# A change to a kernel

A Trainium2 kernel in Tile. Each change is traced through the code before it is run; then its result is given, and at the end why.

## The inputs

From the reference program:

~~~python
kernel_name = 'mk_conv_preact_d4_conv_nchw128_c5f77c'
~~~

The reference program's inputs, by name, type and shape:

~~~text
x: float32 [8, 128, 56, 56]
L0_conv_W_qkv: float32 [128, 384]
L0_conv_b_qkv: float32 [384]
L0_conv_lepe_w: float32 [128, 1, 3, 3]
L0_conv_lepe_b: float32 [128]
L0_conv_W_o: float32 [128, 128]
L0_conv_b_o: float32 [128]
L1_conv_gamma: float32 [128]
L1_conv_beta: float32 [128]
L1_conv_w_in: float32 [256, 128]
L1_conv_b_in: float32 [256]
L1_conv_w_ih: float32 [512, 256]
L1_conv_b_ih: float32 [512]
L1_conv_w_hh: float32 [512, 512]
L1_conv_b_hh: float32 [512]
L1_conv_w_out: float32 [128, 512]
L1_conv_b_out: float32 [128]
L2_conv_w3: float32 [128, 128, 3, 3]
L2_conv_w1: float32 [128, 128]
L2_conv_b: float32 [128, 128]
L3_conv_w1: float32 [128, 128, 3, 3]
L3_conv_w2: float32 [128, 128, 3, 3]
L3_conv_gamma1: float32 [128]
L3_conv_beta1: float32 [128]
L3_conv_mean1: float32 [128]
L3_conv_var1: float32 [128]
L3_conv_gamma2: float32 [128]
L3_conv_beta2: float32 [128]
L3_conv_mean2: float32 [128]
L3_conv_var2: float32 [128]
~~~

## The kernel

This version passes the check below. Parts that the changes do not touch are left out, as marked.

~~~python
import itertools
from contextlib import ExitStack
import numpy as np
import concourse.bass as bass
import concourse.tile as tile
from concourse import mybir
from concourse._compat import with_exitstack
F32 = mybir.dt.float32
I32 = mybir.dt.int32
U32 = mybir.dt.uint32
AF = mybir.ActivationFunctionType
ALU = mybir.AluOpType
AX = mybir.AxisListType
PSUM = bass.MemoryType.PSUM
P = 128
B = 8
HW = 56
NPX = HW * HW
NW = 7
WS = 8
NWIN = NW * NW
# ... lines 22 to 28 stand in the diff
KI, KH = RIN // P, RH // P
PW = HW + 2
EPS = 1e-5
NCH = 28
TC = NPX // NCH
WARM = 64
CL = P // 4
SEAM = 4e-6
@with_exitstack
def conv_stack_kernel(ctx: ExitStack, tc: tile.TileContext, a: dict, out: bass.AP):
    nc = tc.nc
    const = ctx.enter_context(tc.tile_pool(name="const", bufs=1))
    xpool = ctx.enter_context(tc.tile_pool(name="x", bufs=1))
    small = ctx.enter_context(tc.tile_pool(name="small", bufs=2))
# ... lines 43 to 58 stand in the diff
    nc.vector.memset(eps, EPS)
    def inv_std(var, n, name):
        sd = small.tile([P, n], F32, name=f"sd_{name}", tag=f"sd{n}")
        nc.scalar.activation(sd, var, AF.Sqrt, bias=eps)
        r = small.tile([P, n], F32, name=f"r_{name}", tag=f"r{n}")
        nc.vector.reciprocal(r, sd)
        return sd, r
    def channel_stats(b, mv, name):
        st = small.tile([P, NBLK, 6], F32, name=f"st_{name}", tag="st")
        for i in range(NBLK):
            nc.vector.bn_stats(st[:, i, :], X[:, b, i * BLK : (i + 1) * BLK])
        nc.vector.bn_aggr(mv, st.rearrange("p i s -> p (i s)"))
    def group_stats(mean, var, n, psum, tag, name):
        pm = psum.tile([P, n], F32, name=f"pm_{name}", tag=tag)
        nc.tensor.matmul(pm, gavg, mean, start=True, stop=True)
        gm = small.tile([P, n], F32, name=f"gm_{name}", tag=f"gm{n}")
        nc.vector.tensor_copy(gm, pm)
        d = small.tile([P, n], F32, name=f"d_{name}", tag=f"d{n}")
        nc.vector.tensor_sub(d, mean, gm)
        e = small.tile([P, n], F32, name=f"e_{name}", tag=f"e{n}")
        nc.vector.tensor_mul(e, d, d)
        nc.vector.tensor_add(e, e, var)
        pv = psum.tile([P, n], F32, name=f"pv_{name}", tag=tag)
        nc.tensor.matmul(pv, gavg, e, start=True, stop=True)
        return gm, d, pv
    def group_norm(b, psum, tag, name, mv=None):
        if mv is None:
            mv = small.tile([P, 2], F32, name=f"mv_{name}", tag="mv")
            channel_stats(b, mv, name)
        gm, _, pv = group_stats(mv[:, 0:1], mv[:, 1:2], 1, psum, tag, name)
        _, r = inv_std(pv, 1, name)
# ... lines 90 to 130 stand in the diff
        nc.scalar.dma_start(m1, a["m1"])
        w1 = const.tile([P, P], F32, name="w1")
        nc.scalar.dma_start(w1, a["w1_t"])
        bmat = const.tile([P, P], F32, name="bmat")
        nc.scalar.dma_start(bmat, a["L2_conv_b"])
        bsum = const.tile([P, 1], F32, name="bsum")
        nc.vector.tensor_reduce(bsum, bmat, AX.X, ALU.add)
        nc.vector.tensor_mul(w1, w1, m1)
        def vec3(name):
            t = const.tile([P, 1], F32, name=f"v3_{name}", tag=f"v3_{name}")
            nc.scalar.dma_start(t, a["L3_conv_" + name].rearrange("(p o) -> p o", o=1))
            return t
        bn = []
        for n in ("1", "2"):
            ga, be, me, va = (vec3(x + n) for x in ("gamma", "beta", "mean", "var"))
            _, s = inv_std(va, 1, f"l3_{n}")
            sc = const.tile([P, 1], F32, name=f"bns{n}", tag=f"bns{n}")
            nc.vector.tensor_mul(sc, s, ga)
            sh = const.tile([P, 1], F32, name=f"bnh{n}", tag=f"bnh{n}")
# ... lines 150 to 240 stand in the diff
        ps_1 = pre.enter_context(tc.tile_pool(name="ps_1", bufs=1, space=PSUM))
        win_t = c1.tile([P, RIN], F32, name="win_t")
        nc.sync.dma_start(win_t, a["w_in_t"])
        wih = c1.tile([P, KI, RH], F32, name="wih")
        nc.sync.dma_start(wih, a["w_ih_t"].rearrange("(k p) h -> p k h", p=P))
        whh = c1.tile([P, KH, RH], F32, name="whh")
        nc.sync.dma_start(whh, a["w_hh_t"].rearrange("(k p) h -> p k h", p=P))
        wout = c1.tile([P, KH, P], F32, name="wout")
        nc.sync.dma_start(wout, a["w_out_t"].rearrange("(k p) o -> p k o", p=P))
        def vec(name, n):
            t = c1.tile([P, n], F32, name=f"v_{name}", tag=f"v_{name}")
# ... lines 252 to 258 left out
        for m in range(KI):
            pb = ps_1.tile([P, 1], F32, name=f"pbeta_{m}", tag="pa")
            nc.tensor.matmul(pb, win_t[:, m * P : (m + 1) * P], beta, start=True, stop=True)
            nc.vector.tensor_add(bine[:, m : m + 1], pb, bin_[:, m : m + 1])
        mv = c1.tile([P, B, 2], F32, name="mv1")
        for b in range(B):
            channel_stats(b, mv[:, b, :], f"l1_{b}")
        mean = c1.tile([P, B], F32, name="mean1")
        nc.vector.tensor_copy(mean, mv[:, :, 0])
        var = c1.tile([P, B], F32, name="var1")
        nc.vector.tensor_copy(var, mv[:, :, 1])
        gm, d, pv = group_stats(mean, var, B, ps_1, "pa", "l1")
        sd, r = inv_std(pv, B, "l1")
# ... lines 272 to 274 left out
        nc.vector.tensor_reduce(mu, t, AX.X, ALU.add)
        nc.vector.tensor_scalar(mu, mu, 1.0 / B, None, ALU.mult)
        nc.vector.tensor_scalar(t, t, mu, None, ALU.subtract)
# ... lines 278 to 283 left out
        nc.vector.tensor_reduce(vb, vr, AX.X, ALU.add)
        nc.vector.tensor_scalar(vb, vb, 1.0 / B, None, ALU.mult)
        _, rb = inv_std(vb, 1, "l1b")
        nc.vector.tensor_mul(rb, rb, gamma)
        scl = c1.tile([P, B], F32, name="scl")
        nc.vector.tensor_scalar(scl, r, rb, None, ALU.mult)
        ctr = c1.tile([P, B], F32, name="ctr")
        nc.vector.scalar_tensor_tensor(ctr, sd, mu, gm, ALU.mult, ALU.add)
        pre.close()
        fast = ExitStack()
        row = fast.enter_context(tc.tile_pool(name="row", bufs=2))
        ps_r = fast.enter_context(tc.tile_pool(name="ps_r", bufs=2, space=PSUM))
        ps_a = fast.enter_context(tc.tile_pool(name="ps_a", bufs=2, space=PSUM))
        Xc = X.rearrange("p b (c t) -> p t c b", t=TC)
        seam = row.tile([P, KH, NCH - 1, B], F32, name="seam", bufs=1)
        kept = dram.tile([WARM, P, KH, NCH, B], F32, name="kept")
# ... lines 300 to 303 left out
        def prepare(s):
            src = Xc[:, pixel(s) : pixel(s) + 2, :, :]
            xn = row.tile([P, 2, NCH, B], F32, name=f"xn_{s}", tag="xn")
            for t in range(2):
                nc.gpsimd.tensor_tensor(
                    xn[:, t], src[:, t],
                    ctr.rearrange("p (o b) -> p o b", o=1).broadcast_to((P, NCH, B)), ALU.subtract,
                )
                nc.gpsimd.tensor_tensor(
                    xn[:, t], xn[:, t],
                    scl.rearrange("p (o b) -> p o b", o=1).broadcast_to((P, NCH, B)), ALU.mult,
                )
            inp = row.tile([P, KI, 2, NCH, B], F32, name=f"inp_{s}", tag="inp")
            for m in range(KI):
                pi = ps_a.tile([P, 2, NCH, B], F32, name=f"pi_{s}_{m}", tag="pi")
                nc.tensor.matmul(pi, win_t[:, m * P : (m + 1) * P], xn, start=True, stop=True)
                th = row.tile([P, 2, NCH, B], F32, name=f"th_{s}_{m}", tag="th")
                nc.scalar.activation(th, pi, AF.Tanh, bias=bine[:, m : m + 1])
                nc.vector.scalar_tensor_tensor(
                    inp[:, m], pi, bine[:, m : m + 1], th, ALU.add, ALU.subtract,
                )
            return inp
        def recall(s):
            g = row.tile([P, KH, NCH, B], F32, name=f"g_{s}", tag="g", bufs=4)
            nc.sync.dma_start(g, kept[known(s)])
            return g
        def step(s, x, prev, hs, between=None):
            ps = [ps_r.tile([P, 2, NCH, B], F32, name=f"ps_{s}_{f}", tag=f"ps{f}") for f in range(2)]
            fresh = known(s) is None
            def mm(f, ks, h):
                for i in range(2):
                    m = 2 * f + i
                    for k in ks:
# ... lines 337 to 346 left out
            if s < WARM:
                g = row.tile([P, KH, NCH, B], F32, name=f"gk_{s}", tag="gk", bufs=4)
                for m in range(KH):
                    nc.vector.tensor_scalar(g[:, m], ps[m // 2][:, m % 2], bg[:, m : m + 1], None, ALU.add)
# ... lines 351 to 354 left out
            for f in range(2):
                if prev:
                    mm(f, (2, 3), True)
                if fresh:
                    for i in range(2):
                        m = 2 * f + i
                        nc.scalar.activation(hs[f][:, s % 2, i], ps[f][:, i], AF.Tanh, bias=bg[:, m : m + 1])
                else:
                    v = row.tile([P, 2, NCH, B], F32, name=f"v_{s}_{f}", tag=f"v{f}")
                    nc.vector.tensor_tensor(v, ps[f], x[:, 2 * f : 2 * f + 2], ALU.add)
                    nc.scalar.activation(hs[f][:, s % 2], v, AF.Tanh)
        def outputs(s, hs):
            dst = Xc[:, pixel(s) : pixel(s) + 2, :, :]
            po = ps_a.tile([P, 2, NCH, B], F32, name=f"po_{s}", tag="po")
            def part(ks):
                for k in ks:
                    nc.tensor.matmul(po, wout[:, k, :], hs[k // 2][:, :, k % 2], start=(k == 0), stop=(k == KH - 1))
            def end():
                part((2, 3))
                for t in range(2):
                    nc.vector.scalar_tensor_tensor(dst[:, t], po[:, t], bout, dst[:, t], ALU.add, ALU.add)
            return [lambda: part((0, 1)), end]
        with tc.manual_schedule(engines={mybir.EngineType.PE}):
            END = WARM + TC
            x, prev, todo = prepare(0), None, []
            for s in range(0, END, 2):
                hs = [row.tile([P, 2, 2, NCH, B], F32, name=f"hs{f}_{s}", tag=f"hs{f}", bufs=3) for f in range(2)]
                for t in range(2):
                    if known(s) is not None:
                        x = recall(s + t)
                    if todo:
                        todo.pop(0)()
                    step(s + t, x, hs if t else prev, hs)
                    if t == 0 and s + 2 < END and known(s + 2) is None:
                        nxt = prepare(s + 2)
                x, prev = nxt, hs
                if s >= WARM:
                    todo = outputs(s, hs)
                if s + 2 == WARM:
                    first = [row.tile([P, 2, 2, NCH, B], F32, name=f"first{f}", tag=f"hs{f}", bufs=3) for f in range(2)]
# ... lines 395 to 406 left out
        held = c1.tile([P, 1], F32, name="held")
        nc.vector.tensor_reduce(held, seam.rearrange("p k c b -> p (k c b)"), AX.X, ALU.min)
# ... lines 409 to 411 left out
        nc.tensor.matmul(pn, held, ones, start=True, stop=True)
# ... lines 413 to 415 left out
        flag = nc.values_load(broken[0:1, 0:1], min_val=0, max_val=1,
                              skip_runtime_bounds_check_because="the result of a comparison")
# ... lines 418 to 421 left out
    with ExitStack() as l2:
        c2 = l2.enter_context(tc.tile_pool(name="c2", bufs=1))
        ps_g = l2.enter_context(tc.tile_pool(name="ps_g", bufs=2, space=PSUM))
# ... lines 425 to 432 left out
        def normed(b, pad, name, mv=None):
            gm, r = group_norm(b, ps_g, "pg", name, mv)
# ... lines 435 to 445 left out
        def spread(b):
            pad = pads2[b % 2]
            normed(b, pad, f"l2_{b}")
            flat = pad.rearrange("p u v -> p (u v)")
# ... lines 450 to 458 left out
        def layer2(b):
            pad = pads2[b % 2]
            rows = g3.rearrange("p r (u v) -> p r u v", v=PW)
            for i in range(NBLK):
                cols = slice(i * BLK, (i + 1) * BLK)
# ... lines 464 to 504 left out
        for i in range(2):
            e = c3.tile([P, WS, PW], F32, name=f"edge{i}", tag=f"edge{i}")
            nc.gpsimd.memset(e[:, :, 0:PW:PW - 1], 0.0)
            edges.append(e)
        def column_sums(v, rows, img):
            d = [img[:, :, k : k + 2 * H2 - 1 : 2] for k in range(4)]
            nc.gpsimd.tensor_tensor(v[:, 0, rows, :], d[0], d[2], ALU.subtract)
            nc.vector.tensor_tensor(v[:, 1, rows, :], d[1], d[2], ALU.add)
            nc.vector.tensor_tensor(v[:, 2, rows, :], d[2], d[1], ALU.subtract)
            nc.gpsimd.tensor_tensor(v[:, 3, rows, :], d[1], d[3], ALU.subtract)
        def conv3(u, v, i, name):
            pc = ps_w.tile([P, 4, 256], F32, name=name, tag="pw")
            m = [pc[:, k, : WS * H2].rearrange("p (y x) -> p y x", x=H2) for k in range(4)]
            for k in (1, 2, 0, 3):
                for dy in range(3):
                    nc.tensor.matmul(
                        m[k], u[:, dy, k, :], v[:, k, i * WS + dy : i * WS + dy + WS, :],
                        start=(dy == 0), stop=(dy == 2),
                    )
            c = blk.tile([P, WS, H2], F32, name=f"c_{name}", tag="c")
            nc.scalar.copy(c, m[1])
            t = blk.tile([P, 2, WS, H2], F32, name=f"t_{name}", tag="t")
            nc.vector.tensor_tensor(t[:, 0], c, m[2], ALU.add)
            nc.vector.tensor_tensor(t[:, 1], c, m[2], ALU.subtract)
            y = blk.tile([P, WS, H2, 2], F32, name=f"y_{name}", tag="yy")
            nc.vector.tensor_tensor(y[:, :, :, 0], t[:, 0], m[0], ALU.add)
            nc.vector.tensor_tensor(y[:, :, :, 1], t[:, 1], m[3], ALU.subtract)
            return y.rearrange("p y x o -> p y (x o)")
        def prepare(b):
            end = {}
            mv = small.tile([P, 2], F32, name=f"mv3_{b}", tag="mv")
            def norm():
                gm, r = normed(b, pad3, f"l3_{b}", mv)
                sh = small.tile([P, 1], F32, name=f"sh_{b}", tag="sh")
                nc.vector.tensor_mul(sh, gm, r)
                nc.vector.tensor_sub(sh, bn[1][1], sh)
                end.update(r=r, sh=sh)
            half = HW // 2
            sums = lambda y: column_sums(va, slice(1 + y, 1 + y + half), pad3[:, 1 + y : 1 + y + half, :])
            stats = lambda: channel_stats(b, mv, f"l3_{b}")
            return end, [stats, norm, lambda: sums(0), lambda: sums(half)]
        def layer3(b, end):
            then, steps = prepare(b + 1) if b + 1 < B else (None, [])
            for i in range(NBLK):
                y = conv3(ua, va, i, f"pc3a_{b}_{i}")
                mid = edges[(b * NBLK + i) % len(edges)]
                nc.scalar.activation(mid[:, :, 1 : 1 + HW], y, AF.Relu, bias=bn[0][1], scale=bn[0][0])
                column_sums(vb, slice(1 + i * WS, 1 + (i + 1) * WS), mid)
                if i == NBLK - 2 and steps:
                    steps.pop(0)()
            for i in range(NBLK):
                cols = slice(i * BLK, (i + 1) * BLK)
                y = conv3(ub, vb, i, f"pc3b_{b}_{i}")
                u = blk.tile([P, WS, HW], F32, name=f"u_{b}_{i}", tag="u")
                nc.scalar.activation(u, y, AF.Identity, bias=end["sh"], scale=bn[1][0])
                u = u.rearrange("p u v -> p (u v)")
                nc.vector.scalar_tensor_tensor(u, X[:, b, cols], end["r"], u, ALU.mult, ALU.add)
                y = blk.tile([P, BLK], F32, name=f"y_{b}_{i}", tag="y")
                nc.vector.scalar_tensor_tensor(y, u, 0.0, X[:, b, cols], ALU.max, ALU.add)
                nc.sync.dma_start(out[b][:, cols], y)
                if steps:
                    steps.pop(0)()
            return then
        end, steps = prepare(0)
        for step in steps:
# ... lines 570 to 572 left out
def sequential_rnn(tc, a, X, c1, win_t, wih, whh, wout, bine, bg, bout, ctr, scl):
    nc = tc.nc
    with ExitStack() as st:
        seq = st.enter_context(tc.tile_pool(name="seq", bufs=1))
        row = st.enter_context(tc.tile_pool(name="seqrow", bufs=2))
        ps_r = st.enter_context(tc.tile_pool(name="sps_r", bufs=1, space=PSUM))
        ps_h = st.enter_context(tc.tile_pool(name="sps_h", bufs=1, space=PSUM))
        ps_a = st.enter_context(tc.tile_pool(name="sps_a", bufs=2, space=PSUM))
        _sequential_rnn(tc, a, X, seq, row, ps_r, ps_h, ps_a, win_t, wih, whh, wout, bine, bg, bout, ctr, scl)
def _sequential_rnn(tc, a, X, c1, row, ps_r, ps_h, ps_a, win_t, wih, whh, wout, bine, bg, bout, ctr, scl):
    nc = tc.nc
    xg = [c1.tile([P, HW, KH, B], F32, name=f"xg{i}", tag=f"xg{i}") for i in range(2)]
    hs = [
        [c1.tile([P, HW, 2, 32], F32, name=f"hs{i}{f}", tag=f"hs{i}{f}") for f in range(2)]
# ... lines 587 to 592 left out
    RB = HW * B
    uid = itertools.count()
    def gate_inputs(off, dst):
        u = next(uid)
        state = {}
        def norm():
            xn = row.tile([P, HW, B], F32, name=f"xn_{u}", tag="xn")
            view = xn.rearrange("p t b -> p b t")
            nc.gpsimd.tensor_tensor(
                view, X[:, :, bass.ds(off, HW)],
                ctr.rearrange("p (b o) -> p b o", o=1).broadcast_to((P, B, HW)), ALU.subtract,
            )
            nc.gpsimd.tensor_tensor(
                xn, xn, scl.rearrange("p (o b) -> p o b", o=1).broadcast_to((P, HW, B)), ALU.mult
            )
            state["xn"] = xn.rearrange("p t b -> p (t b)")
            state["inp"] = row.tile([P, KI, RB], F32, name=f"inp_{u}", tag="inp")
        def shrink(m):
            pi = ps_a.tile([P, RB], F32, name=f"pi_{u}_{m}", tag="pa")
            nc.tensor.matmul(pi, win_t[:, m * P : (m + 1) * P], state["xn"], start=True, stop=True)
            th = row.tile([P, RB], F32, name=f"th_{u}_{m}", tag="th")
            nc.scalar.activation(th, pi, AF.Tanh, bias=bine[:, m : m + 1])
            nc.vector.scalar_tensor_tensor(
                state["inp"][:, m, :], pi, bine[:, m : m + 1], th, ALU.add, ALU.subtract
            )
        def gate_mm(m, k):
            if k == 0:
                state[m] = ps_a.tile([P, HW, B], F32, name=f"pg_{u}_{m}", tag="pa")
# ... lines 621 to 625 left out
            if k == KI - 1:
                nc.scalar.activation(dst[:, :, m, :], state[m], AF.Identity, bias=bg[:, m : m + 1])
        steps = [norm] + [lambda m=m: shrink(m) for m in range(KI)]
        steps += [lambda m=m, k=k: gate_mm(m, k) for m in range(KH) for k in range(KI)]
        return steps
    def outputs(off, h):
        u = next(uid)
        state = {}
        def mm(k):
            if k == 0:
                state["po"] = ps_a.tile([P, HW, B], F32, name=f"po_{u}", tag="pa")
            nc.tensor.matmul(state["po"], wout[:, k, :], h[k // 2][:, :, k % 2, :B], start=(k == 0), stop=(k == KH - 1))
            if k == KH - 1:
                xr = X[:, :, bass.ds(off, HW)]
                nc.vector.scalar_tensor_tensor(
                    xr, state["po"].rearrange("p t b -> p b t"), bout, xr, ALU.add, ALU.add
                )
        return [lambda k=k: mm(k) for k in range(KH)]
    def recur(i, between):
        u = next(uid)
        todo = list(between)
        every = HW / max(1, len(todo))
        for t in range(HW):
            src, at = (hs[i], t - 1) if t else (hs[1 - i], HW - 1)
            pa = [ps_r.tile([P, RH // 2], F32, name=f"pa_{u}_{t}_{f}", tag=f"pa{f}") for f in range(2)]
            for f in range(2):
                for k in range(KH):
                    nc.tensor.matmul(
                        pa[f][32 * k : 32 * k + 32, :], src[k // 2][:, at, k % 2, :],
                        whh[:, k, f * (RH // 2) : (f + 1) * (RH // 2)], start=True, stop=True,
                    )
            for f in range(2):
                part = row.tile([P, RH // 2], F32, name=f"part_{u}_{t}_{f}", tag=f"part{f}")
                nc.vector.tensor_copy(part, pa[f])
                ph = ps_h.tile([P, 2, B], F32, name=f"ph_{u}_{t}_{f}", tag=f"ph{f}")
                for m in range(2):
                    nc.tensor.matmul(ph[:, m, :], part[:, m * P : (m + 1) * P], hsum, start=True, stop=True)
                g = row.tile([P, 2, B], F32, name=f"g_{u}_{t}_{f}", tag=f"g{f}")
                nc.vector.tensor_add(g, ph, xg[i][:, t, 2 * f : 2 * f + 2, :])
                nc.scalar.activation(hs[i][f][:, t, :, :B], g, AF.Tanh)
            while todo and (len(between) - len(todo)) * every <= t:
                todo.pop(0)()
        for step in todo:
            step()
    def row_pair(off, last):
        recur(0, gate_inputs(off + HW, xg[1]))
        recur(1, outputs(off, hs[0]) + ([] if last else gate_inputs(off + 2 * HW, xg[0])))
        for step in outputs(off + HW, hs[1]):
            step()
    for step in gate_inputs(0, xg[0]):
        step()
    npair = HW // 2
# ... lines 678 to 744 stand in the diff
    ch = np.arange(P)
    one = np.float32
# ... lines 747 to 755 stand in the diff
        "w_out_t": g["L1_conv_w_out"].T[:, ORDER],
        "w3_c": np.stack([w3[r, :, :, :, r, :] for r in range(4)]).transpose(3, 1, 2, 0, 4).reshape(3 * CL, 3, 4, CL),
        "w1_t": g["L2_conv_w1"].T[ORDER][:, ORDER],
        "w1c_t": conv(g["L3_conv_w1"]),
# ... lines 760 to 767 stand in the diff
    for name in ("b_qkv", "lepe_b"):
        a["L0_conv_" + name] = g["L0_conv_" + name]
    a["L0_conv_W_qkv"] = g["L0_conv_W_qkv"][ORDER]
    a["L0_conv_W_o"] = g["L0_conv_W_o"][:, ORDER]
    a["L0_conv_b_o"] = g["L0_conv_b_o"][ORDER]
    for name in ("b_in", "b_ih", "b_hh"):
        a["L1_conv_" + name] = g["L1_conv_" + name]
    for name in ("gamma", "beta", "b_out"):
        a["L1_conv_" + name] = g["L1_conv_" + name][ORDER]
    a["L2_conv_b"] = g["L2_conv_b"][ORDER]
# ... lines 778 to 780 left out
    return {k: np.ascontiguousarray(v) for k, v in a.items()}
def kernel(**inputs):
# ... lines 783 to 786 left out
    for name, v in _layouts(inputs).items():
        arrays[f"in_{name}_dram"] = v
        aps[name] = nc.dram_tensor(f"in_{name}_dram", v.shape, mybir.dt.from_np(v.dtype), kind="ExternalInput").ap()
# ... lines 790 to 793 left out
    y = r.results[0]["out_0_dram"].reshape(B, P, HW, HW)
    return y[:, np.argsort(ORDER)]
~~~

## The check

Each version is built for the chip and then run in the instruction-level simulator with its race detector on. The run must end, and the outputs must be finite and agree with the reference within bounds. A version can fail by a data race, a semaphore race, a deadlock, NaN or inf, wrong values, a read of memory that it has not written, or a refusal by the build. The simulator fills memory that was never written with NaN and refuses most reads of bytes that still belong to an earlier tile. Tile gives a tile its slot at its first write; tiles of one tag take their slots in the order in which the code first writes them, while other ready work may be reordered; a deadlock over slots is found when the kernel is built.

## Change 1, to the kernel above

~~~diff
--- before.py
+++ after.py
@@ -22,7 +22,6 @@
 WPX = WS * WS
 BLK = NW * WPX
 NBLK = NPX // BLK
-HEADS = 8
 TOPK = 4
 QSCALE = 128.0 ** -0.5
 RIN, RH = 256, 512
@@ -43,16 +42,13 @@
     dram = ctx.enter_context(tc.tile_pool(name="dram", bufs=1, space=bass.MemoryType.DRAM))
     X = xpool.tile([P, B, NPX], F32, name="X")
     xkeep = dram.tile([B, P, NPX], F32, name="xkeep")
-    def load_const(name, shape):
-        t = const.tile(shape, F32, name=f"c_{name}", tag=f"c_{name}")
+    def load_const(name, shape, pool=None):
+        t = (pool or const).tile(shape, F32, name=f"c_{name}", tag=f"c_{name}")
         nc.scalar.dma_start(t, a[name])
         return t
     for b in range(2):
         nc.sync.dma_start(X[:, b, :], a["x"][b])
-    ident = load_const("ident", [P, P])
     gavg = load_const("gavg", [P, P])
-    hmask = load_const("hmask", [P, HEADS])
-    pmask = load_const("pmask", [P, 2])
     for b in range(2, B):
         nc.sync.dma_start(X[:, b, :], a["x"][b])
     eps = const.tile([P, 1], F32, name="eps")
@@ -90,41 +86,44 @@
         return gm, r
     with ExitStack() as l0:
         c0 = l0.enter_context(tc.tile_pool(name="c0", bufs=1))
-        samp = l0.enter_context(tc.tile_pool(name="samp", bufs=1))
+        samp = l0.enter_context(tc.tile_pool(name="samp", bufs=2))
         strip = l0.enter_context(tc.tile_pool(name="strip", bufs=2))
         win = l0.enter_context(tc.tile_pool(name="win", bufs=2))
         ps_s = l0.enter_context(tc.tile_pool(name="ps_s", bufs=2, space=PSUM))
         ps_t = l0.enter_context(tc.tile_pool(name="ps_t", bufs=1, space=PSUM))
         ps_o = l0.enter_context(tc.tile_pool(name="ps_o", bufs=1, space=PSUM))
         ps_p = l0.enter_context(tc.tile_pool(name="ps_p", bufs=1, space=PSUM))
+        ident = load_const("ident", [P, P], c0)
+        hmask = load_const("hmask", [P, 4], c0)
+        own = load_const("own", [P, P], c0)
         wqkv = c0.tile([P, 3 * P], F32, name="wqkv")
         nc.scalar.dma_start(wqkv, a["L0_conv_W_qkv"])
         wo = c0.tile([P, P], F32, name="wo")
         nc.scalar.dma_start(wo, a["L0_conv_W_o"])
-        lw = c0.tile([P, 9], F32, name="lw")
-        nc.scalar.dma_start(lw, a["lepe_w"])
         bqkv = c0.tile([P, 3], F32, name="bqkv")
         nc.scalar.dma_start(bqkv, a["L0_conv_b_qkv"].rearrange("(c p) -> p c", p=P))
         bv_row = c0.tile([P, P], F32, name="bv_row")
         nc.scalar.dma_start(
             bv_row, a["L0_conv_b_qkv"][2 * P : 3 * P].rearrange("(o c) -> o c", o=1).broadcast_to((P, P))
         )
+        wlep = c0.tile([3 * CL, 3, 4, CL], F32, name="wlep")
+        nc.scalar.dma_start(wlep, a["lepe_d"])
         lb = c0.tile([P, 1], F32, name="lb")
         nc.scalar.dma_start(lb, a["L0_conv_lepe_b"].rearrange("(p o) -> p o", o=1))
         bo = c0.tile([P, 1], F32, name="bo")
         nc.scalar.dma_start(bo, a["L0_conv_b_o"].rearrange("(p o) -> p o", o=1))
         bqs = c0.tile([P, 1], F32, name="bqs")
         nc.vector.tensor_scalar(bqs, bqkv[:, 0:1], QSCALE, None, ALU.mult)
-        wl = c0.tile([P, 9, P], F32, name="wl")
-        for t in range(9):
-            nc.vector.tensor_scalar(wl[:, t, :], wo, lw[:, t : t + 1], None, ALU.mult)
-        pb = ps_p.tile([P, 1], F32, name="pb", tag="pp")
-        nc.tensor.matmul(pb, wo, lb, start=True, stop=True)
-        obias = c0.tile([P, 1], F32, name="obias")
-        nc.vector.tensor_add(obias, pb, bo)
-        vimg = c0.tile([P, PW, PW], F32, name="vimg")
-        nc.gpsimd.memset(vimg[:, 0:PW:PW - 1, :], 0.0)
-        nc.gpsimd.memset(vimg[:, :, 0:PW:PW - 1], 0.0)
+        vimg = [dram.tile([P, PW, PW], F32, name=f"vimg{i}", tag=f"vimg{i}") for i in range(2)]
+        vpix = [dram.tile([NWIN + 1, WPX, P], F32, name=f"vpix{i}", tag=f"vpix{i}") for i in range(2)]
+        zero = c0.tile([P, 2, PW], F32, name="zero")
+        nc.gpsimd.memset(zero, 0.0)
+        vrow = []
+        for i in range(2):
+            nc.sync.dma_start(vimg[i][:, 0:PW:PW - 1, :], zero)
+            t = c0.tile([P, WS, PW], F32, name=f"vrow{i}", tag=f"vrow{i}")
+            nc.gpsimd.memset(t[:, :, 0:PW:PW - 1], 0.0)
+            vrow.append(t)
         w3 = const.tile([3 * CL, 3, 4, CL], F32, name="w3")
         nc.scalar.dma_start(w3, a["w3_c"])
         m1 = const.tile([P, P], F32, name="m1")
@@ -150,91 +149,257 @@
             nc.vector.tensor_mul(sh, me, sc)
             nc.vector.tensor_sub(sh, be, sh)
             bn.append((sc, sh))
-        for b in range(B):
-            gm, r = group_norm(b, ps_p, "pp", f"l0_{b}")
-            xw = samp.tile([P, NWIN, WPX], F32, name=f"xw_{b}", tag="xw")
-            for i in range(NW):
+        xw = samp.tile([P, NWIN, WPX], F32, name="xw", bufs=1)
+        xwf = xw.rearrange("p w x -> p (w x)")
+        qs, ks, selrs, lepes, os_ = {}, {}, {}, {}, {}
+        def preparation(b):
+            st = {}
+            xm = samp.tile([P, NWIN], F32, name=f"xm_{b}", tag="xm", bufs=1)
+            kT = samp.tile([P, NWIN, WPX], F32, name=f"kT_{b}", tag="kT")
+            mv = small.tile([P, 2], F32, name=f"mv0_{b}", tag="mv0")
+            ks[b] = kT
+            def stats():
+                channel_stats(b, mv, f"l0_{b}")
+            def norm():
+                st["gm"], st["r"] = group_norm(b, ps_p, "pp", f"l0_{b}", mv)
+            def keys(i):
+                wins, cols = slice(i * NW, (i + 1) * NW), slice(i * BLK, (i + 1) * BLK)
                 nc.vector.tensor_scalar(
-                    xw[:, i * NW : (i + 1) * NW, :].rearrange("p j (u v) -> p j u v", v=WS),
-                    X[:, b, i * BLK : (i + 1) * BLK].rearrange("p (u j v) -> p j u v", u=WS, v=WS),
-                    gm, r, ALU.subtract, ALU.mult,
-                )
-            xwf = xw.rearrange("p w x -> p (w x)")
-            xm = win.tile([P, NWIN], F32, name=f"xm_{b}", tag="xm", bufs=1)
-            nc.vector.tensor_reduce(xm, xw, AX.X, ALU.add)
-            qk_win = []
-            for s, (mul, bias) in enumerate(((QSCALE / WPX, bqs), (1.0 / WPX, bqkv[:, 1:2]))):
-                pw = ps_p.tile([P, NWIN], F32, name=f"pw_{b}_{s}", tag="pp")
-                nc.tensor.matmul(pw, wqkv[:, s * P : (s + 1) * P], xm, start=True, stop=True)
-                t = win.tile([P, NWIN], F32, name=f"qkw_{b}_{s}", tag=f"qkw{s}", bufs=1)
-                nc.vector.tensor_scalar(t, pw, mul, bias, ALU.mult, ALU.add)
-                qk_win.append(t)
-            pl = ps_p.tile([NWIN, NWIN], F32, name=f"pl_{b}", tag="pp")
-            nc.tensor.matmul(pl, qk_win[0], qk_win[1], start=True, stop=True)
-            logit = win.tile([NWIN, NWIN], F32, name=f"logit_{b}", tag="logit", bufs=1)
-            nc.vector.tensor_copy(logit, pl)
-            top = win.tile([NWIN, 8], F32, name=f"top_{b}", tag="top", bufs=1)
-            nc.vector.max(top, logit)
-            topi = win.tile([NWIN, 8], U32, name=f"topi_{b}", tag="topi", bufs=1)
-            nc.vector.max_index(topi, top, logit)
-            sel = win.tile([NWIN, TOPK], I32, name=f"sel_{b}", tag="sel", bufs=1)
-            nc.vector.tensor_scalar(sel, topi[:, :TOPK], float(NWIN - 1), None, ALU.min)
-            selr = win.tile([1, NWIN * TOPK], I32, name=f"selr_{b}", tag="selr")
-            nc.sync.dma_start(selr, sel)
-            kT = samp.tile([P, NWIN, WPX], F32, name=f"kT_{b}", tag="kT")
-            kTf = kT.rearrange("p w x -> p (w x)")
-            vpx = samp.tile([P, NWIN, P], F32, name=f"vpx_{b}", tag="vpx")
-            for i in range(NW):
-                cols = slice(i * BLK, (i + 1) * BLK)
-                pk = ps_s.tile([P, BLK], F32, name=f"pk_{b}_{i}", tag="ps_s")
+                    xw[:, wins, :].rearrange("p j (u v) -> p j u v", v=WS),
+                    X[:, b, cols].rearrange("p (u j v) -> p j u v", u=WS, v=WS),
+                    st["gm"], st["r"], ALU.subtract, ALU.mult,
+                )
+                pk = ps_p.tile([P, BLK], F32, name=f"pk_{b}_{i}", tag="pp")
                 nc.tensor.matmul(pk, wqkv[:, P : 2 * P], xwf[:, cols], start=True, stop=True)
-                nc.vector.tensor_scalar(kTf[:, cols], pk, bqkv[:, 1:2], None, ALU.add)
-                pv = ps_s.tile([P, BLK], F32, name=f"pvt_{b}_{i}", tag="ps_s")
-                nc.tensor.matmul(pv, wqkv[:, 2 * P :], xwf[:, cols], start=True, stop=True)
+                nc.vector.tensor_scalar(
+                    kT[:, wins, :].rearrange("p w x -> p (w x)"), pk, bqkv[:, 1:2], None, ALU.add
+                )
+            def image(i):
+                pv = ps_p.tile([P, BLK], F32, name=f"pvt_{b}_{i}", tag="pp")
+                nc.tensor.matmul(
+                    pv, wqkv[:, 2 * P :], xwf[:, i * BLK : (i + 1) * BLK], start=True, stop=True
+                )
+                t = vrow[i % 2]
                 nc.scalar.activation(
-                    vimg[:, 1 + i * WS : 1 + (i + 1) * WS, 1 : 1 + HW].rearrange(
-                        "p u (j v) -> p j u v", v=WS
-                    ),
+                    t[:, :, 1 : 1 + HW].rearrange("p u (j v) -> p j u v", v=WS),
                     pv.rearrange("p (j u v) -> p j u v", u=WS, v=WS),
                     AF.Identity, bias=bqkv[:, 2:3],
                 )
-            for w0 in range(0, NWIN, 4):
-                n = min(4, NWIN - w0)
-                pv = ps_s.tile([P, 4, P], F32, name=f"pvp_{b}_{w0}", tag="ps_s")
-                for w in range(w0, w0 + n):
-                    for h in (0, WPX):
-                        nc.tensor.matmul(
-                            pv[h : h + WPX, w - w0, :], xw[:, w, :], wqkv[:, 2 * P :],
-                            start=True, stop=True,
-                        )
-                nc.vector.tensor_tensor(
-                    vpx[:, w0 : w0 + n, :], pv[:, :n, :],
-                    bv_row.rearrange("p (o c) -> p o c", o=1).broadcast_to((P, n, P)), ALU.add,
-                )
+                nc.sync.dma_start(vimg[b % 2][:, 1 + i * WS : 1 + (i + 1) * WS, :], t)
+            def pixels(n):
+                w0, m = 8 * n, min(8, NWIN - 8 * n)
+                pv = ps_p.tile([P, 4, P], F32, name=f"pvp_{b}_{n}", tag="pp")
+                for w in range(m):
+                    h = (w % 2) * WPX
+                    nc.tensor.matmul(
+                        pv[h : h + WPX, w // 2, :], xw[:, w0 + w, :], wqkv[:, 2 * P :], start=True, stop=True
+                    )
+                t = strip.tile([P, 4, P], F32, name=f"vp_{b}_{n}", tag="vp")
+                if m == 8:
+                    nc.vector.tensor_tensor(
+                        t, pv, bv_row.rearrange("p (o c) -> p o c", o=1).broadcast_to((P, 4, P)), ALU.add
+                    )
+                    nc.sync.dma_start(
+                        vpix[b % 2][w0 : w0 + 8].rearrange("(n h) x c -> (h x) n c", h=2), t
+                    )
+                else:
+                    nc.vector.tensor_tensor(t[:WPX, 0, :], pv[:WPX, 0, :], bv_row[:WPX, :], ALU.add)
+                    nc.sync.dma_start(vpix[b % 2][w0], t[:WPX, 0, :])
+            def means():
+                nc.vector.tensor_reduce(xm, xw, AX.X, ALU.add)
+                st["qk"] = []
+                for s, (mul, bias) in enumerate(((QSCALE / WPX, bqs), (1.0 / WPX, bqkv[:, 1:2]))):
+                    pw = ps_p.tile([P, NWIN], F32, name=f"pw_{b}_{s}", tag="pp")
+                    nc.tensor.matmul(pw, wqkv[:, s * P : (s + 1) * P], xm, start=True, stop=True)
+                    t = samp.tile([P, NWIN], F32, name=f"qkw_{b}_{s}", tag=f"qkw{s}", bufs=1)
+                    nc.vector.tensor_scalar(t, pw, mul, bias, ALU.mult, ALU.add)
+                    st["qk"].append(t)
+            def route():
+                pl = ps_p.tile([NWIN, NWIN], F32, name=f"pl_{b}", tag="pp")
+                nc.tensor.matmul(pl, st["qk"][0], st["qk"][1], start=True, stop=True)
+                logit = samp.tile([NWIN, NWIN], F32, name=f"logit_{b}", tag="logit", bufs=1)
+                nc.vector.tensor_copy(logit, pl)
+                top = samp.tile([NWIN, 8], F32, name=f"top_{b}", tag="top", bufs=1)
+                nc.vector.max(top, logit)
+                topi = samp.tile([NWIN, 8], U32, name=f"topi_{b}", tag="topi", bufs=1)
+                nc.vector.max_index(topi, top, logit)
+                sel = samp.tile([NWIN, TOPK], I32, name=f"sel_{b}", tag="sel", bufs=1)
+                nc.vector.tensor_scalar(sel, topi[:, :TOPK], float(NWIN - 1), None, ALU.min)
+                selrs[b] = samp.tile([1, NWIN * TOPK], I32, name=f"selr_{b}", tag="selr")
+                nc.sync.dma_start(selrs[b], sel)
+            steps = {3: stats, 8: norm, 44: means, 45: route}
             for i in range(NW):
-                cols = slice(i * BLK, (i + 1) * BLK)
-                pq = ps_p.tile([P, BLK], F32, name=f"pq_{b}_{i}", tag="pp")
-                nc.tensor.matmul(pq, wqkv[:, :P], xwf[:, cols], start=True, stop=True)
-                q = strip.tile([P, NW, WPX], F32, name=f"q_{b}_{i}", tag="q")
-                nc.vector.tensor_scalar(
-                    q.rearrange("p j x -> p (j x)"), pq, bqkv[:, 0:1], QSCALE, ALU.add, ALU.mult
-                )
-                o = strip.tile([P, WS, HW], F32, name=f"o_{b}_{i}", tag="o")
-                for j in range(NW):
-                    window(nc, win, ps_s, ps_t, ps_o, ident, hmask, pmask, selr, kT, vpx, q, o, b, i, j)
-                py = ps_p.tile([P, WS, HW], F32, name=f"py_{b}_{i}", tag="pp")
-                for t in range(9):
+                steps[10 + 5 * i] = lambda i=i: keys(i)
+                steps[11 + 5 * i] = lambda i=i: image(i)
+                if i:
+                    steps[12 + 5 * i] = lambda i=i: pixels(i - 1)
+            steps[43] = lambda: pixels(NW - 1)
+            return steps
+        def queries(b, i):
+            pq = ps_p.tile([P, BLK], F32, name=f"pq_{b}_{i}", tag="pp")
+            nc.tensor.matmul(pq, wqkv[:, :P], xwf[:, i * BLK : (i + 1) * BLK], start=True, stop=True)
+            q = strip.tile([P, NW, WPX], F32, name=f"q_{b}_{i}", tag="q")
+            nc.vector.tensor_scalar(
+                q.rearrange("p j x -> p (j x)"), pq, bqkv[:, 0:1], QSCALE, ALU.add, ALU.mult
+            )
+            qs[b, i] = q
+        def neighbours(b, i):
+            t = strip.tile([3 * CL, 4, (WS + 2) * PW], F32, name=f"v3_{b}_{i}", tag="v3", bufs=1)
+            flat = vimg[b % 2].rearrange("(g c) u v -> c g (u v)", c=CL)
+            for k in range(3):
+                n = (WS + 2) * PW - k
+                nc.sync.dma_start(
+                    t[k * CL : (k + 1) * CL, :, :n], flat[:, :, i * WS * PW + k : i * WS * PW + k + n]
+                )
+            return t
+        def depthwise(b, i, v3):
+            rows = v3.rearrange("p g (u v) -> p g u v", v=PW)
+            pl = ps_p.tile([P, WS, HW], F32, name=f"plep_{b}_{i}", tag="pp")
+            for dy in range(3):
+                for g in range(4):
                     nc.tensor.matmul(
-                        py, wl[:, t, :],
-                        vimg[:, i * WS + t // 3 : i * WS + t // 3 + WS, t % 3 : t % 3 + HW],
-                        start=(t == 0), stop=False,
+                        pl[g * CL : (g + 1) * CL], wlep[:, dy, g, :], rows[:, g, dy : dy + WS, :HW],
+                        start=(dy == 0), stop=(dy == 2),
                     )
-                nc.tensor.matmul(py, wo, o, start=False, stop=True)
-                nc.vector.scalar_tensor_tensor(
-                    X[:, b, cols], py.rearrange("p u v -> p (u v)"), obias, X[:, b, cols],
-                    ALU.add, ALU.add,
-                )
-            nc.sync.dma_start(xkeep[b], X[:, b, :])
+            t = strip.tile([P, WS, HW], F32, name=f"lep_{b}_{i}", tag="lep")
+            nc.scalar.activation(t, pl, AF.Identity, bias=lb)
+            lepes[b, i] = t
+        def project(b, i):
+            o, cols = os_.pop((b, i)), slice(i * BLK, (i + 1) * BLK)
+            t = lepes.pop((b, i))
+            nc.gpsimd.tensor_add(t, t, o[:, 0])
+            nc.gpsimd.tensor_add(t, t, o[:, 1])
+            py = ps_p.tile([P, BLK], F32, name=f"py_{b}_{i}", tag="pp")
+            nc.tensor.matmul(py, wo, t.rearrange("p u v -> p (u v)"), start=True, stop=True)
+            nc.vector.scalar_tensor_tensor(X[:, b, cols], py, bo, X[:, b, cols], ALU.add, ALU.add)
+            if i == NW - 1:
+                nc.sync.dma_start(xkeep[b], X[:, b, :])
+        wins = {}
+        def gather(W):
+            b, w = divmod(W, NWIN)
+            i, j = divmod(w, NW)
+            _, idx = nc.values_load_multi_w_load_instructions(
+                selrs[b][0:1, w * TOPK : (w + 1) * TOPK],
+                engines=[mybir.EngineType.Pool, mybir.EngineType.SP],
+                min_val=0, max_val=NWIN - 1,
+                skip_runtime_bounds_check_because="indices of maxima over 49 values, clamped to 48",
+            )
+            kw = win.tile([P, TOPK, WPX], F32, name=f"ks_{W}", tag="ks", bufs=3)
+            vw = win.tile([P, 2, P], F32, name=f"vs_{W}", tag="vs", bufs=4)
+            for t in range(TOPK):
+                nc.gpsimd.tensor_copy(kw[:, t : t + 1, :], ks[b][:, bass.ds(idx[t], 1), :])
+                h = (t % 2) * WPX
+                nc.sync.dma_start(
+                    vw[h : h + WPX, t // 2, :],
+                    vpix[b % 2][bass.ds(idx[t], 1)].rearrange("o x c -> (o x) c"),
+                )
+            qm = win.tile([P, 4, WPX], F32, name=f"qm_{W}", tag="qm")
+            nc.gpsimd.tensor_tensor(
+                qm, qs[b, i][:, j : j + 1, :].broadcast_to((P, 4, WPX)),
+                hmask.rearrange("p (h o) -> p h o", o=1).broadcast_to((P, 4, WPX)), ALU.mult,
+            )
+            wins[W] = dict(kw=kw.rearrange("p t x -> p (t x)"), vw=vw, qm=qm)
+        def scores(W):
+            s_ = wins[W]
+            s = ps_s.tile([P, 4, TOPK * WPX], F32, name=f"s_{W}", tag="s")
+            for g in (0, 2, 1, 3):
+                h = slice((g // 2) * 64, (g // 2 + 1) * 64)
+                nc.tensor.matmul(
+                    s[:, g, :], s_["qm"][h, 2 * (g % 2) : 2 * (g % 2) + 2, :], s_["kw"][h], start=True, stop=True
+                )
+            nmax = win.tile([P, 4], F32, name=f"nmax_{W}", tag="nmax")
+            nc.vector.tensor_reduce(nmax, s, AX.X, ALU.max, negate=True)
+            e = win.tile([P, 4, TOPK * WPX], F32, name=f"e_{W}", tag="e")
+            den = win.tile([P, 4], F32, name=f"den_{W}", tag="den")
+            for g in range(4):
+                nc.scalar.activation(
+                    e[:, g, :], s[:, g, :], AF.Exp, bias=nmax[:, g : g + 1], accum_out=den[:, g : g + 1]
+                )
+            rden = win.tile([P, 4], F32, name=f"rden_{W}", tag="rden")
+            nc.vector.reciprocal(rden, den)
+            r = win.tile([P, 4, CL], F32, name=f"rc_{W}", tag="rc")
+            nc.gpsimd.tensor_tensor(
+                r, rden.rearrange("p (g o) -> p g o", o=1).broadcast_to((P, 4, CL)),
+                own.rearrange("p (g c) -> p g c", c=CL), ALU.mult,
+            )
+            s_.update(e=e, r=r)
+        def turn(W):
+            s_ = wins[W]
+            s_["eT"] = []
+            for c in range(2):
+                pt = ps_t.tile([P, 4, P], F32, name=f"pt_{W}_{c}", tag=f"pt{c}")
+                for g in range(4):
+                    nc.tensor.transpose(pt[:, g, :], s_["e"][:, g, c * P : (c + 1) * P], ident)
+                t = win.tile([P, 4, P], F32, name=f"eT_{W}_{c}", tag=f"eT{c}")
+                if c == 0:
+                    nc.vector.tensor_copy(t, pt)
+                else:
+                    nc.scalar.copy(t, pt)
+                s_["eT"].append(t)
+        def values(W):
+            b, w = divmod(W, NWIN)
+            i, j = divmod(w, NW)
+            s_ = wins.pop(W)
+            po = ps_o.tile([P, 2, 2, WPX], F32, name=f"po_{W}", tag="po")
+            nc.tensor.transpose(
+                po[:, 1].rearrange("p h x -> p (h x)"), s_["r"].rearrange("p g c -> p (g c)"), ident
+            )
+            for g in range(4):
+                ch = slice(g * CL, (g + 1) * CL)
+                for c in range(2):
+                    nc.tensor.matmul(
+                        po[ch, 0].rearrange("p h x -> p (h x)"), s_["vw"][:, c, ch], s_["eT"][c][:, g, :],
+                        start=(c == 0), stop=(c == 1),
+                    )
+            d = win.tile([P, 2, WPX], F32, name=f"d_{W}", tag="d")
+            nc.scalar.copy(d, po[:, 1])
+            if j == 0:
+                os_[b, i] = strip.tile([P, 2, WS, HW], F32, name=f"o_{b}_{i}", tag="o")
+            nc.vector.tensor_tensor(
+                os_[b, i][:, :, :, j * WS : (j + 1) * WS],
+                po[:, 0].rearrange("p h (u v) -> p h u v", v=WS),
+                d.rearrange("p h (u v) -> p h u v", v=WS), ALU.mult,
+            )
+        with tc.manual_schedule(engines={mybir.EngineType.PE}):
+            steps = preparation(0)
+            for at in sorted(steps):
+                steps[at]()
+            queries(0, 0)
+            v3 = neighbours(0, 0)
+            for W in range(2):
+                gather(W)
+            scores(0)
+            END = B * NWIN
+            for W in range(END + 1):
+                b, w = divmod(W, NWIN)
+                i, j = divmod(w, NW)
+                if w == 0 and b < B:
+                    steps = preparation(b + 1) if b + 1 < B else {}
+                if W + 2 < END:
+                    gather(W + 2)
+                if W + 1 < END:
+                    scores(W + 1)
+                if j == 2 and b < B:
+                    depthwise(b, i, v3)
+                    following = (b, i + 1) if i + 1 < NW else (b + 1, 0)
+                    if following[0] < B and following[1]:
+                        v3 = neighbours(*following)
+                if j == 4 and b < B:
+                    if i + 1 < NW:
+                        queries(b, i + 1)
+                    elif b + 1 < B:
+                        queries(b + 1, 0)
+                if W:
+                    values(W - 1)
+                if W < END:
+                    turn(W)
+                if j == 1 and W > 1:
+                    project(*divmod(W // NW - 1, NW))
+                if w in steps:
+                    steps[w]()
+                if w == NWIN - 2 and b + 1 < B:
+                    v3 = neighbours(b + 1, 0)
+            project(B - 1, NW - 1)
     with ExitStack() as l1:
         c1 = l1.enter_context(tc.tile_pool(name="c1", bufs=1))
         pre = ExitStack()
@@ -678,67 +843,6 @@
     with tc.For_i(0, npair - 1, 1) as i:
         row_pair(i * (2 * HW), False)
     row_pair((npair - 1) * 2 * HW, True)
-def window(nc, win, ps_s, ps_t, ps_o, ident, hmask, pmask, selr, kT, vpx, q, o, b, i, j):
-    w = i * NW + j
-    nm = f"{b}_{w}"
-    _, idx = nc.values_load_multi_w_load_instructions(
-        selr[0:1, w * TOPK : (w + 1) * TOPK], engines=[mybir.EngineType.Pool],
-        min_val=0, max_val=NWIN - 1,
-        skip_runtime_bounds_check_because="indices of maxima over 49 values, clamped to 48",
-    )
-    ks = win.tile([P, TOPK, WPX], F32, name=f"ks_{nm}", tag="ks")
-    vs = win.tile([P, 2, P], F32, name=f"vs_{nm}", tag="vs")
-    for t in range(TOPK):
-        nc.gpsimd.tensor_copy(ks[:, t : t + 1, :], kT[:, bass.ds(idx[t], 1), :])
-    for t in range(TOPK):
-        half = slice((t % 2) * WPX, (t % 2 + 1) * WPX)
-        nc.gpsimd.tensor_copy(vs[half, t // 2 : t // 2 + 1, :], vpx[half, bass.ds(idx[t], 1), :])
-    ksf = ks.rearrange("p t x -> p (t x)")
-    qm = win.tile([P, HEADS, WPX], F32, name=f"qm_{nm}", tag="qm")
-    nc.gpsimd.tensor_tensor(
-        qm, q[:, j : j + 1, :].broadcast_to((P, HEADS, WPX)),
-        hmask.rearrange("p (h o) -> p h o", o=1).broadcast_to((P, HEADS, WPX)), ALU.mult,
-    )
-    s = ps_s.tile([P, 4, TOPK * WPX], F32, name=f"s_{nm}", tag="ps_s")
-    for g in range(4):
-        nc.tensor.matmul(s[:, g, :], qm[:, 2 * g : 2 * g + 2, :], ksf, start=True, stop=True)
-    nmax = win.tile([P, 4], F32, name=f"nmax_{nm}", tag="nmax")
-    nc.vector.tensor_reduce(nmax, s, AX.X, ALU.max, negate=True)
-    e = win.tile([P, 4, TOPK * WPX], F32, name=f"e_{nm}", tag="e")
-    den = win.tile([P, 4], F32, name=f"den_{nm}", tag="den")
-    for g in range(4):
-        nc.scalar.activation(
-            e[:, g, :], s[:, g, :], AF.Exp, bias=nmax[:, g : g + 1], accum_out=den[:, g : g + 1]
-        )
-    rden = win.tile([P, 4], F32, name=f"rden_{nm}", tag="rden")
-    nc.vector.reciprocal(rden, den)
-    for g in range(4):
-        nc.vector.tensor_scalar(e[:, g, :], e[:, g, :], rden[:, g : g + 1], None, ALU.mult)
-    eT = []
-    for c in range(2):
-        pt = ps_t.tile([P, 4, P], F32, name=f"pt_{nm}_{c}", tag=f"pt{c}")
-        for g in range(4):
-            nc.tensor.transpose(pt[:, g, :], e[:, g, c * P : (c + 1) * P], ident)
-        t = win.tile([P, 4, P], F32, name=f"eT_{nm}_{c}", tag=f"eT{c}")
-        if c == 0:
-            nc.vector.tensor_copy(t, pt)
-        else:
-            nc.scalar.copy(t, pt)
-        eT.append(t)
-    po = ps_o.tile([P, 2, WPX], F32, name=f"po_{nm}", tag="po")
-    for g in range(4):
-        ch = slice(32 * g, 32 * g + 32)
-        for c in range(2):
-            nc.tensor.matmul(
-                po[ch].rearrange("p h x -> p (h x)"), vs[:, c, ch], eT[c][:, g, :],
-                start=(c == 0), stop=(c == 1),
-            )
-    oh = win.tile([P, WPX], F32, name=f"oh_{nm}", tag="oh")
-    nc.vector.tensor_scalar(oh, po[:, 0, :], pmask[:, 0:1], None, ALU.mult)
-    nc.vector.scalar_tensor_tensor(
-        o[:, :, j * WS : (j + 1) * WS], po[:, 1, :].rearrange("p (u v) -> p u v", v=WS), pmask[:, 1:2],
-        oh.rearrange("p (u v) -> p u v", v=WS), ALU.mult, ALU.add,
-    )
 ORDER = np.arange(P).reshape(CL, 4).T.reshape(P)
 def _layouts(inputs):
     g = {k: np.asarray(v) for k, v in inputs.items()}
@@ -747,9 +851,13 @@
     same = ORDER[:, None] % 4 == ORDER[None, :] % 4
     conv = lambda w: w[ORDER][:, ORDER].transpose(1, 2, 3, 0).reshape(P, 9, P)
     w3 = conv(g["L2_conv_w3"]).reshape(4, CL, 3, 3, 4, CL)
+    lepe = np.zeros((3, CL, 3, 4, CL), one)
+    lepe[:, np.arange(CL), :, :, np.arange(CL)] = (
+        g["L0_conv_lepe_w"].reshape(4, CL, 3, 3).transpose(1, 3, 2, 0)
+    )
     a = {
         "x": g["x"][:, ORDER].reshape(B, P, NPX),
-        "lepe_w": g["L0_conv_lepe_w"].reshape(P, 9),
+        "lepe_d": lepe.reshape(3 * CL, 3, 4, CL),
         "w_in_t": g["L1_conv_w_in"].T[ORDER],
         "w_ih_t": g["L1_conv_w_ih"].T,
         "w_hh_t": g["L1_conv_w_hh"].T,
@@ -760,8 +868,8 @@
         "w2c_t": conv(g["L3_conv_w2"]),
         "ident": np.eye(P, dtype=one),
         "gavg": (ORDER[:, None] // 4 == ORDER[None, :] // 4).astype(one) / one(4),
-        "hmask": (ch[:, None] // 16 == np.arange(HEADS)[None, :]).astype(one),
-        "pmask": (ch[:, None] // 16 % 2 == np.arange(2)[None, :]).astype(one),
+        "hmask": (ch[:, None] // 16 % 4 == np.arange(4)[None, :]).astype(one),
+        "own": (ch[:, None] // 64 == ch[None, :] // 16 % 2).astype(one),
         "hsum": (ch[:, None] % 32 == np.arange(B)[None, :]).astype(one),
         "m1": (~same).astype(one),
     }
~~~

### Trace

1. The hunks in order.
 - HEADS goes. `ident` and `hmask` move to pool `c0`, where `own` is added, `pmask` goes, and `load_const` takes a pool.
 - `samp` gets bufs=2. `wl`, `lw`, `obias` and SBUF `vimg` give way to `wlep`, DRAM `vimg`/`vpix` pairs, `zero` and two `vrow` tiles.
 - The per-image loop becomes a pipeline over W = 0..392 under a PE manual schedule: `preparation`, `queries`, `neighbours`, `depthwise`, `project`, `gather`, `scores`, `turn`, `values`.
 - `window` is deleted.
 - `_layouts` gains `lepe_d`, `own` and a 4-wide `hmask`.

2. PSUM space. `ps_s`: `s` is 4*256*4 = 4096 B, two banks, two bufs, 4 banks. `pt0`, `pt1`: 2. `po` is 1024 B: 1. `pp`: 1. The sum is exactly 8.

3. SBUF space, each tile rounded to 32 B.
 - X is 100352. `const` is gavg 512, eps 32, w3 1536, m1/w1/bmat 1536, bsum 32, eight vectors 256, bn 128: 4032.
 - `small` is about 1216.
 - `c0` is 512+32+512+1536+512+32+512+1536+96+480+3712 = 9472.
 - `samp` is xw 12544, xm 224, kT 25088, qkw 448, logit 224, top/topi/sel 96, selr 1600: 40224.
 - `strip` is vp 4096, q 3584, v3 9280, lep 3584, o 7168: 27712.
 - `win` is ks 3072, vs 4096, qm 2048, nmax/den/rden 192, e 8192, rc 1024, eT 8192, d 1024: 27840.
 - The total is 210848. The Trainium skill's SBUF page gives about 208 KiB usable, 212992. It fits with about 2,000 B left, which is tight.

4. Is `xw`, with one buffer, overwritten before its last reader? `keys(i)` for image b+1 runs at w = 10+5i. `queries(b,i)` runs at w = 7(i-1)+4 = 7i-3. For i=1: 4 against 15. i=3: 18 against 25. i=6: 39 against 40. The read is always written first, so Tile records a write-after-read. `queries(b+1,0)` at w=46 follows `keys(0)` at 10. The margin is one window, but it holds.

5. Does `pixels` read windows not yet normalised? `pixels(i-1)` at 12+5i needs windows up to 8i-1, and `keys(i)` has covered up to 7i+6. For i=6 that is 47 against 48. `pixels(6)` has w0=48, m=1, and both its write and its DMA take only `t[:WPX, 0, :]`. Window w sits at half w%2, column w//2, and "(n h) x c -> (h x) n c" sends it to w0+2n+h. The layouts agree. `vpix` row 49 is unwritten, but `sel` is clamped to 48.

6. Depthwise, first row: partition (k,c) holds `flat` from offset k, so `rows[:, g, dy+u, v]` is the image at row dy+u, column v+k. For k=2 the last two of 580 elements stay unwritten. The matmul reads at most index 9*58+55 = 577, and 577 is written (n=578). At i=6 the source ends at 2784+580 = 3364 = 58*58, in bounds. Rows 0 and 57 come from `zero`; columns 0 and 57 come from the memset in `vrow`.
 `lepe[:, ar, :, :, ar]` has separated advanced indices, so its shape is (CL,3,3,4); the right side, transposed (1,3,2,0), is (c, kx, dy, g). That matches. The four accumulation groups open together lie in different 32-partition quadrants, which the PSUM page states are independent. `lb` is now added before `wo`, and `bo` after, equal to the old `obias`.

7. `scores`: do two row tiles write one bank? Contraction uses rows 0-63 for g=0,1 and 64-127 for g=2,3. `s[:, 0:2]` fills 2048 B, bank 0; `s[:, 2:4]` is bank 1. In the order 0,2,1,3 each row tile keeps its own bank, so the collision the PSUM page describes between row tiles cannot arise. Heads: `hmask` is p//16 % 4; g=2 takes half 1, mask entries 0,1, that is heads 4,5, channels 64-95. Correct.

8. `values`: the transpose fills `po[:, 1]`, then eight matmuls fill `po[ch, 0]`. The start at c=0 clears bits of the quadrant's bank, not data, and nothing accumulates later in `po[:, 1]`. At c=1 the columns of `po[ch,0]` have bits set and add. `nc.scalar.copy(d, po[:, 1])` shares the bank with the matmuls, but it follows them in the code and Tile serialises engines by bank. The multiply has one PSUM input. `own` selects the head of each channel, so `o[:,0]+o[:,1]` restores the output. Key order: `vw` has t=2c in partitions 0-63 and 2c+1 above, as does `e[:, g, c*P:(c+1)*P]`.

9. Slot cycles, middle trip W: `vw(W+2)` needs `values(W-2)`, done in trip W-1. `ks(W+2)` needs `scores(W-1)`; `qm(W+2)` needs `scores(W)`; both precede. `e(W+1)` needs `turn(W-1)`, earlier. `eT(W)` needs `values(W-2)`.
 `rc(W+1)` needs `values(W-1)`, which PE executes later in the same trip. Does PE need `rc(W+1)` before it? No: between them stand only depthwise and query matmuls, fed by DMA, ACT and DVE. So it waits without a cycle.

10. `o`: row i+1 is first written at W=7i+8; row i-1 was released by `project` at 7i+1. `lep` and `q` likewise have at most two live. `v3` with one buffer is reloaded only after `depthwise`; the next image's first load is at w=47, after `image(6)` at w=41. `pp` tiles are opened and evacuated one at a time in PE order.

11. Ends: `selrs[b+1]` exists from w=45 and the first `gather` for it is at w=47. At W=1 `project` is skipped by W>1. At W=392, j=0, `values(391)` runs, `steps` is empty, then `project(7,6)`. W=386 gives row 54. All 56 rows are projected once.

12. Engines and names: GpSimd touches only SBUF (`kw`, `qm`, `r`, `t`). The SP engine gets its own index register through `engines=[Pool, SP]`. DRAM tiles come from a Tile pool, so write-then-read is tracked, also with a dynamic index. Whether left-out lines of later layers use `ident`, now in a closed pool, cannot be seen; no printed later line does.

13. Weighing: no fault found. The riskiest access is the `xw` overwrite by `keys(6)` at w=40, closed by `queries(b, i + 1)` at j == 4, w=39; next is the SBUF total. The forecast is a pass.

Verdict before the run: it passes the check (chance of passing: 80 in 100).

### Result

The version passed the check.

## Why change 1 passed

A near version deadlocked:

~~~text
DeadlockException: Deadlock detected!
Tile mv0_4_11280 (needed by I-11579, InstBNStatsAggregate from kernel.py::66) is waiting for a slot of tag 'mv0' of pool 'small' (bufs=2); all of that tag's slots are held by mv0_2_4040, mv0_3_7660.
Tile xw_1_436 (needed by I-1226, InstTensorScalarPtr from kernel.py::168) is waiting for a slot of tag 'xw' of pool 'samp' (bufs=1); all of that tag's slots are held by xw_0_185.
Tile st_l0_6_18811 (needed by I-18812, InstBNStats from kernel.py::65) is waiting for a slot of tag 'st' of pool 'small' (bufs=2); all of that tag's slots are held by st_l0_4_11571, st_l0_5_15191.
[cut]
~~~

From that version to this one (the hunks that bear on the fault; 4 others are left out):

~~~diff
--- before.py
+++ after.py
@@ -150,13 +150,12 @@
             nc.vector.tensor_sub(sh, be, sh)
             bn.append((sc, sh))
+        xw = samp.tile([P, NWIN, WPX], F32, name="xw", bufs=1)
+        xwf = xw.rearrange("p w x -> p (w x)")
         qs, ks, selrs, lepes, os_ = {}, {}, {}, {}, {}
         def preparation(b):
             st = {}
-            xw = samp.tile([P, NWIN, WPX], F32, name=f"xw_{b}", tag="xw", bufs=1)
-            xwf = xw.rearrange("p w x -> p (w x)")
             xm = samp.tile([P, NWIN], F32, name=f"xm_{b}", tag="xm", bufs=1)
             kT = samp.tile([P, NWIN, WPX], F32, name=f"kT_{b}", tag="kT")
             mv = small.tile([P, 2], F32, name=f"mv0_{b}", tag="mv0")
-            st.update(xw=xw)
             ks[b] = kT
             def stats():
~~~

The easiest break is `xw`, the normalised image: one buffer shared by two images at once. `keys(i)` of image b+1 writes it at w = 10+5i, while `queries(b,i)` of image b reads it at w = 7i-3, the last row at 39.

The passing version allocates `xw` once, ahead of `preparation`. Each write by `keys(i)` then depends only on earlier reads of the same windows, and for every row from 1 to 6 the read comes first in the code: 4 before 15, up to 39 before 40. Row 0 is read before image b's loop starts. Dependences that follow code order form no cycle with the manual PE order.

The near version allocated a fresh `xw_{b}` per image with `bufs=1`. The slot of `xw_0` frees only after its last reader, the `queries` matmul at w = 39. The first write of `xw_1` comes at w = 10, and the `pk` matmul that reads it stands ahead of that `queries` on PE. Each waits for the other. The message states it: `xw_1_436` waits while the slot is "held by xw_0_185"; I-1226 is likely the normalisation in `keys`. The `mv0` and `st` waits are likely a consequence. The deciding rule, one release per tile after all its accessors, comes from Tile's behaviour and the message.

On a chip. No chip run of this version is shown, and a pass in the simulator leaves that open.

The trace in hindsight. The forecast was right. Step 4 decided it: its row counts hold (4 against 15, 18 against 25, 39 against 40) and show each read placed before its overwrite. It did not say that this suffices only because `xw` is one tile for all images; the slot-release cycle was not considered for it, though step 9 looked for such cycles on other tags. Step 3's total recounts to 210848 B, about 2,000 B under the usable space of about 208 KiB. The result settles that space doubt, and the one in step 12 about later uses of `ident` in left-out lines, as far as the checker goes.

To carry over. When a pipelined loop lets the next image overwrite a one-buffer tile piece by piece under a manual PE order, check whether it is one tile or a new tile per image: a new tile waits for every reader of the old one, including those later in that order.
